# A change to a kernel

A Trainium2 kernel in raw Bass. Each change is traced through the code before it is run; then its result is given, and at the end why.

## The inputs

The reference program's inputs, by name, type and shape:

~~~text
L0_attn_hidden_states: float32 [4, 512, 512]
L0_attn_Wq: float32 [512, 2048]
L0_attn_Wk: float32 [512, 2048]
L0_attn_Wv: float32 [512, 2048]
L0_attn_Wo: float32 [2048, 512]
L0_attn_bo: float32 [512]
L0_ffn_gate_w: float32 [8, 512]
L0_ffn_gate_proj_w: float32 [8, 256, 512]
L0_ffn_up_proj_w: float32 [8, 256, 512]
L0_ffn_down_proj_w: float32 [8, 512, 256]
L0_c: float32 [4, 512]
L0_wmod: float32 [512, 3072]
L1_attn_W_in: float32 [1024, 512]
L1_attn_W_out: float32 [512, 1024]
L1_attn_A_theta: float32 [2, 512, 16]
L1_attn_B_real: float32 [2, 512, 16]
L1_attn_B_imag: float32 [2, 512, 16]
L1_attn_C_real: float32 [2, 512, 16]
L1_attn_C_imag: float32 [2, 512, 16]
L1_attn_norm_w: float32 [512]
L1_ffn_w_gate: float32 [512, 2048]
L1_ffn_w_up: float32 [512, 2048]
L1_ffn_w_down: float32 [2048, 512]
L1_c: float32 [4, 512]
L1_wmod: float32 [512, 3072]
~~~

## The kernel

This version passes the check below. Parts that the changes do not touch are left out, as marked.

~~~python
import math
from contextlib import ExitStack
import concourse.bass as bass
from concourse import mybir
F32 = mybir.dt.float32
F32R = mybir.dt.float32r
BF16 = mybir.dt.bfloat16
I32 = mybir.dt.int32
U32 = mybir.dt.uint32
ALU = mybir.AluOpType
ACT = mybir.ActivationFunctionType
AX_X = mybir.AxisListType.X
P = 128
NB = 4
S = 512
H = 512
NT = S // P
# ... lines 18 to 20 left out
GD = 4
# ... lines 22 to 27 left out
HI, LO = 0, 1
# ... lines 29 to 82 left out
def tail_of(stage, g, b):
    if stage == "C":
        return None
    if b > 0:
        return stage, g, b - 1
    if isinstance(g, int) and g == 0:
        return None
    return stage, g - 1, 3
# ... lines 91 to 123 left out
RING = plan_ring()
# ... lines 125 to 133 left out
    tail = tail_of(stage, g, b)
# ... lines 135 to 141 left out
def walk(eng, pro, step_a, front, slots, back, step_c, step_d, epi):
    def grouped(step, groups):
        for b in range(NB):
            step(0, b)
        with eng.Fori(1, groups - 1) as g:
            for b in range(NB):
                step(g, b)
        for b in range(NB):
            step(groups - 1, b)
    pro()
    grouped(step_a, GA)
    front()
    slots()
    back()
    for b in range(NB):
        step_c(b)
    grouped(step_d, GD)
    epi()
def build(nc, x_in, wa, wbe, wdn, winout, coef, cT, wmod0, wmod1, gwT, bo, norm_w, out, rows_d_):
    rows_d = nc.dram_tensor("mod_rows_d", (N_ROWS, NB, H), F32, kind="Internal").ap()
    hs_d = nc.dram_tensor("hs_d", (HS_ROWS, HP), F32, kind="Internal").ap()
    u_d = nc.dram_tensor("u_d", (SPARE + NB * S, H), F32, kind="Internal").ap()
    ws_d = nc.dram_tensor("ws_d", (GE, 2, 6, P, 512), F32, kind="Internal").ap()
    with ExitStack() as ctx:
        def sb(name, shape, dt=F32):
            return ctx.enter_context(nc.sbuf_tensor(name, shape, dt))
        def sem(name):
            return ctx.enter_context(nc.semaphore(name))
        x = sb("x", [P, NB * NT, H])
        stage = sb("stage", [P, 2, 1024])
        tmp = sb("tmp", [P, 2, S])
# ... lines 173 to 225 left out
        (hT, hF, (hg, hts, sgs, pps, at, tab, sm), (_, mst), (_, WB), (W1a, W2, _, W1b), (_, xw), (_, mw, prow), (_, x0),
         (_, h1), (_, dg)) = shared(
            [lambda a: a("hT", [P, 2, NC, NB * S], F32R), lambda a: a("hF", [P, NC, NB * S]), over_hT, over_lo, over_both,
# ... lines 229 to 232 left out
        def over_a(a):
            return (a("kt", [P, 2, 2, 256], F32R), a("vt", [P, 2, 2, 2, VW], F32R), a("qt", [P, 2, 2, S], F32R),
                    a("ot", [P, 2, 2, S], F32R), a("kvb", [P, 2, 2, P], F32R), a("rr", [P, 2, S]),
                    a("bor", [P, H]), a("colrow", [NB, H]), a("kvs", [P, 2, VW]))
        def over_ot(a):
            return a("before_num", [P, 5136]), a("num", [P, 2, S])
# ... lines 239 to 242 left out
        def over_c(a):
            return (a("M_", [P, 4096], F32R), a("crow", [P, H]), a("sqj", [P, S], BF16), a("yn", [P, NT, S]),
                    a("between_cmv", [P, 8224 - 4096 - 512 - 256 - 2048]), a("cmv", [P, len(STATS) * NT, 2]),
                    a("cst", [P, 4, len(STATS) * NT]), a("csum", [P, NB * NT]))
        def over_d(a):
            return (a("hh", [P, 4, S]), a("mx", [P, S]), a("fl", [P, 6, S], BF16), a("ad", [P, 4, 2, S], F32R))
        ((_, wm), (kt, vt, qt, ot, kvb, rr, bor, colrow, kvs), (_, num), h2, (_, yt, gbt), (M_, crow, sqj, yn, _, cmv, cst, csum),
         (hh, mx, fl, ad)) = shared([over_pro, over_a, over_ot, over_front, over_slots, over_c, over_d])
        hold3 = sb("hold3", [P, 9232])
        wkv = W1a[:, :].rearrange("p (s c n) -> p s c n", s=2, c=NC)
        wq = W1b[:, 0:2048].rearrange("p (s c n) -> p s c n", s=2, c=NC)
        wo = W1b[:, 2048:4096].rearrange("p (s c n) -> p s c n", s=2, c=2)
        esp = W2[:, :].rearrange("p (x s n) -> p x s n", x=2, s=2)
        M = M_[:, :].rearrange("p (s c n) -> p s c n", s=2, c=NC)
        gud = [w[:, :].rearrange("p (r s u c n) -> p r s u c n", r=2, s=2, u=2, c=NC) for w in (W1a, W1b)]
# ... lines 258 to 263 stand in the diff
            if len(shape) == 2:
                v = v.rearrange("p (a b) -> p a b", a=shape[0])
            elif len(shape) == 3:
                v = v.rearrange("p (a b c) -> p a b c", a=shape[0], b=shape[1])
            return v
        pmask, base, desc = scratch(0, NT + 1, 8), scratch(40, 8), scratch(48, 8)
# ... lines 270 to 291 left out
        bank = [ctx.enter_context(nc.psum_tensor(f"bank{i}", [P, 512], F32)) for i in range(8)]
        TAIL = bank[2:4]
        NN = [(5, 4), (7, 6)]
        RT = [TAIL[RING[("rt", 0)] % 2][:, 0:NT * 8]] + [bank[0][:, b * 64:b * 64 + NT * 8] for b in range(1, NB)]
        PF = [TAIL[RING[("pf", 0)] % 2][:, 0:(NT + 1) * 8]] + [bank[1][:, b * 64:b * 64 + (NT + 1) * 8] for b in range(1, NB)]
        KV = bank[4:6]
        YB = [6, 0, 5, 1, 7]
        MB = bank[4:8]
        def ln_bank(n):
            if ln_at(*C_LNS[0], 0) <= n <= ln_at(*C_LNS[3], 3):
                return bank[4]
# ... lines 303 to 329 left out
        ring_read = sem("ring_read")
        ring_done = sem("ring_done")
# ... lines 332 to 401 left out
        du_full = sem("d_up_full")
        d_silu = sem("d_silu_done")
        d_h = sem("d_h_done")
        d_abs = sem("d_abs_done")
        d_sp = sem("d_sparsify_chain")
        d_hi = sem("d_act_hi")
        d_lo = sem("d_act_lo")
        out_stored = sem("out_stored")
# ... lines 410 to 414 left out
        def _(sp):
# ... lines 416 to 457 left out
            def load_x_again(b):
# ... lines 459 to 461 left out
                else:
                    sp.wait_ge(ring_done, RING[("tail", "A", GA - 1, {2: 0, 3: 2}[b])] + NT)
                sp.dma_start(x0[:, X0_AT[b], :, :], x_in[b].rearrange("(t p) n -> p t n", p=P)) \
                    .then_inc(x0_loaded[X0_AT[b]], 16)
            def begin_sum(b):
# ... lines 467 to 469 left out
                sp.wait_ge(ring_done, RING[("tail", "A", GA - 1, b)] + NT)
                sp.dma_start(u_d[SPARE + b * S:SPARE + (b + 1) * S, :].rearrange("(t p) n -> p t n", p=P),
                             x[:, b * NT:(b + 1) * NT, :]).then_inc(ud_stored, 16)
            def load_expert(e):
                if e == 0:
                    sp.wait_ge(pj_full, 6 * NB * GA)
                    sp.wait_ge(ring_done, RING[("tail", *LAST_A)] + NT)
# ... lines 477 to 492 left out
            def pro():
# ... lines 494 to 501 left out
            def step_a(g, b):
# ... lines 503 to 549 left out
            def front():
# ... lines 551 to 556 left out
            def slots():
# ... lines 558 to 564 left out
            def back():
                for i in range(SLOTS - NY, SLOTS):
                    sp.wait_ge(us_done[i % NY], added(i))
                for b in range(NB):
                    sp.dma_start(x[:, b * NT:(b + 1) * NT, :],
                                 u_d[SPARE + b * S:SPARE + (b + 1) * S, :].rearrange("(t p) n -> p t n", p=P)) \
# ... lines 571 to 581 left out
            def step_c(b):
                if b > 0:
                    crow_load(b)
            def step_d(g, b):
                if b == 0:
                    wd_slice(g, 4)
                    wd_slice(g, 5)
                if b == 2 and not (isinstance(g, int) and g == GD - 1):
                    for j in range(4):
# ... lines 591 to 603 stand in the diff
        @block.tensor
        def _(pe):
            def mm3(o, lhs, rhs, start, stop, **kw):
                pe.matmul(o, lhs(HI), rhs(HI), start=start, stop=False, **kw)
                pe.matmul(o, lhs(HI), rhs(LO), start=False, stop=False, **kw)
                return pe.matmul(o, lhs(LO), rhs(HI), start=False, stop=stop, **kw)
            def hcol(c, b, t):
                return lambda s: hT[:, s, c, b * S + t * P:b * S + (t + 1) * P]
            def hrow(c, b):
                return lambda s: hT[:, s, c, b * S:(b + 1) * S]
            def ring_slot(n, par):
                if not (isinstance(n, int) and n < 2):
                    pe.wait_ge(ring_read, n - 1)
# ... lines 617 to 632 left out
            def ln_part(ln, i):
# ... lines 634 to 640 left out
                if t == 0:
                    pe.wait_ge(ring_read, n if k == 2 or b == 0 else n - 1)
# ... lines 643 to 645 left out
            def need_h(k, b):
                pe.wait_ge(ring_read if k == 1 else ring_done, ln_end(k, b))
            def rows_back_part(b, i):
# ... lines 649 to 655 left out
                ins = pe.transpose(o[:, c * P:(c + 1) * P], hF[:, c, b * S + t * P:b * S + (t + 1) * P], ident[:, :])
                if c == NC - 1:
                    ins.then_inc(ring_full, 1)
            def router_part(b, i):
# ... lines 660 to 665 left out
                ins = pe.matmul(RT[b][:, t * 8:(t + 1) * 8], hF[:, c, b * S + t * P:b * S + (t + 1) * P], gwr[:, c, :],
# ... lines 667 to 696 left out
            def mod_products(g, b, place):
                for i, use in mod_uses(g, b, place):
# ... lines 699 to 701 left out
                    else:
                        pe.wait_ge(ring_read, RING[("mod", i, "row")] + 1)
# ... lines 704 to 709 left out
            def pro():
# ... lines 711 to 713 left out
                for part in (SA, CA):
                    pe.wait_ge(wm_loaded[part], 16)
                    mod_product(bank[part], wm[:, part, :], 0).then_inc(mrow_full, 1)
                for part in (SA, CA):
                    pe.wait_ge(mrow_copied, part + 1)
                    mod_columns(bank[6 + part], prow[:, part, :]).then_inc(col_full, 1)
# ... lines 720 to 736 left out
            def tails(stage_, g, b):
# ... lines 738 to 740 left out
                n0 = ring_before(stage_, g, b)
                {"A": tail_a, "D": tail_d}[tail[0]](tail[1], tail[2], n0)
            def step_a(g, b):
# ... lines 744 to 830 left out
            def front():
# ... lines 832 to 850 left out
            def rows_transpose(i):
# ... lines 852 to 856 left out
                for c in range(NC):
                    last = pe.transpose(bank[4][:, c * MT:(c + 1) * MT], hg[:, i % 3, 3 + c * P:3 + (c + 1) * P], ident[:, :])
                last.then_inc(th_full, 1)
            def gate_up(i):
# ... lines 861 to 869 left out
                for c in range(NC):
                    last = mm3(bank[i % 2][:, :], lambda s, c=c: hts[:, i % 2, s, c, :], lambda s, c=c: w(s, c),
# ... lines 872 to 877 left out
            def act_transpose(i):
# ... lines 879 to 883 left out
                for k in range(2):
                    last = pe.transpose(bank[5][:, k * MT:(k + 1) * MT], pps[:, i % 2, k * P:(k + 1) * P], ident[:, :])
                last.then_inc(ta_full, 1)
            def down(i):
# ... lines 888 to 894 left out
                for k in range(2):
                    last = mm3(bank[6 + i % 2][:, :], lambda s, k=k: at[:, i % 2, s, k, :], lambda s, k=k: w(s, k),
                               k == 0, k == 1)
                last.then_inc(dn_full, 1)
            def slots():
# ... lines 900 to 909 left out
            def back():
                for half in range(2):
                    ln_transposes((2, 0), half)
            def step_c(b):
# ... lines 914 to 917 left out
                for t in range(NT):
                    n = NT * b + t
                    y, o = bank[YB[n % 5]], TAIL[t % 2]
                    if n >= 5:
                        pe.wait_ge(y_read, n - 4)
                    if n < 2:
                        pe.wait_ge(ring_read, ln_at(2, 0, 2 + n) + 1)
                    else:
                        pe.wait_ge(res_read, n - 1)
                    for c in range(NC):
                        if t == 0:
                            pe.wait_ge(ring_done, ln_at(2, b, c) + 1)
                        h = hcol(c, b, t)
                        for wl, wr in ((HI, HI), (HI, LO), (LO, HI)):
                            at_ends = c == 0 and (wl, wr) == (HI, HI), c == NC - 1 and wl == LO
                            product = pe.matmul(y[:, :], h(wl), M[:, wr, c, :], start=at_ends[0], stop=at_ends[1])
                            gated = pe.matmul(o[:, c * P:(c + 1) * P], h(wl), dg[:, b, wr, c, :],
                                              start=at_ends[0], stop=at_ends[1], skip_group_check=True)
                        if c == NC - 1:
                            product.then_inc(y_full, 1)
                            gated.then_inc(res_full, 1)
                        if c < 2:
                            ln_part(C_LNS[b], NT * t + 2 * c)
# ... lines 941 to 953 stand in the diff
                s = g * NB + b
                first = isinstance(g, int) and g == 0
                if first:
                    need_h(3, b)
                for r in range(4):
                    if first and b == 0 and r < 2:
# ... lines 960 to 962 left out
                    if not (first and b == 0 and r < 2):
                        pe.wait_ge(d_h, s * 4 + (r - 1))
                    for u, o, full in ((0, bank[r % 2], dg_full), (1, bank[4 + r % 2], du_full)):
                        for c in range(NC):
                            last = mm3(o[:, :], lambda h, c=c: gud[r // 2][:, r % 2, h, u, c, :], hrow(c, b),
# ... lines 968 to 975 left out
                tails("D", g, b)
            def epi():
                tail_d(GD - 1, 3, RING[("tail", "D", GD - 1, 3)])
            walk(pe, pro, step_a, front, slots, back, step_c, step_d, epi)
        @block.scalar
        def _(act):
            def load_row(stage_, g, b):
                kind = {"A": R_GA0, "D": R_GB1}[stage_]
                if b == 0 and isinstance(g, int) and g == (GA - 1 if stage_ == "A" else 0):
                    act.wait_ge(row_stored[kind], 16)
                if stage_ == "A":
                    if b >= 2:
                        act.wait_ge(ring_read, RING[("tail", "A", GA - 1, b - 2)] + NT)
                elif isinstance(g, int) and g == 0 and b < 2:
                    act.wait_ge(ring_read, RING[("tail", "A", GA - 1, b + 2)] + NT)
                elif b >= 2:
                    act.wait_ge(ring_read, ring_at(stage_, g, b - 2) + NT)
                elif isinstance(g, int):
                    act.wait_ge(ring_read, RING[("tail", stage_, g - 1, b + 2)] + NT)
                else:
                    act.wait_ge(ring_read, g * (NB * NT) + (RING[("tail", stage_, 1, b + 2)] - 2 * NB * NT + NT))
                act.dma_start(row[:, b % 2, :], rows_d[kind, b, :].partition_broadcast(P)) \
                    .then_inc(row_full[b % 2], 16)
            def wsplit(count, j, dst):
                act.wait_ge(stage_full[j % 2], count)
                act.activation(dst, stage[:, j % 2, :], ACT.Copy).then_inc(split_hi, 1)
# ... lines 1002 to 1007 left out
            def split_e(g, j):
                wsplit((g - 1) * 64 + 16 * (j // 2 + 5), j, esp[:, j % 2, HI, :])
            def split_d(g, j):
                w = (W1a, W1a, W1b, W1b)[j] if j < 4 else None
                dst = w[:, (j % 2) * 2048:(j % 2) * 2048 + 1024] if j < 4 else \
                    W2[:, (j - 4) * 1024:(j - 3) * 1024]
                wsplit(g * 48 + (8 * BASE_D + 16 * (j // 2 + 1)), j, dst)
            def ln_out(ln, half):
# ... lines 1016 to 1018 left out
                n0 = RING[("ln", k, b, half)]
                if k == 0:
                    act.wait_ge(col_done, 2)
                elif k == 1:
                    act.wait_ge(ring_done, RING[("mod", 8, "col")] + 1)
                if n0 > 0:
                    act.wait_ge(ring_read, n0)
                for i in range(2):
                    ln_out_chunk(ln, 2 * half + i)
            def ln_out_chunk(ln, c):
# ... lines 1029 to 1031 left out
                if k == 1:
                    act.activation(hF[:, c, b * S:(b + 1) * S], TAIL[n % 2][:, :], ACT.Identity,
                                   scale=modc[:, 1, 1, c, b:b + 1], bias=modc[:, 1, 0, c, b:b + 1]) \
                        .then_inc(ring_read, 1)
                    return
                if n >= 2:
                    act.wait_ge(ring_done, n - 1)
                act.activation(tmp[:, n % 2, :], ln_bank(n)[:, :], ACT.Identity,
                               scale=modc[:, k, 1, c, b:b + 1], bias=modc[:, k, 0, c, b:b + 1]) \
                    .then_inc(ring_read, 1)
                act.wait_ge(ring_read, n + 1)
                act.activation(hT[:, HI, c, b * S:(b + 1) * S], tmp[:, n % 2, :], ACT.Copy) \
# ... lines 1044 to 1055 left out
            def rows_out(b, half):
                n0 = RING[("hb", b, half)]
                act.wait_ge(ring_read, n0)
                for i in range(2):
                    act.wait_ge(ring_full, n0 + i + 1)
                    act.activation(xn_of(1, b)[:, 2 * half + i, :], TAIL[(n0 + i) % 2][:, :], ACT.Copy) \
                        .then_inc(ring_read, 1)
# ... lines 1063 to 1068 left out
            def pro():
# ... lines 1070 to 1086 left out
            def matrix_hi():
                for m in range(NC):
                    act.wait_ge(m_full, m + 1)
                    act.activation(M[:, HI, m, :], MB[m][:, :], ACT.Copy).then_inc(m_hi, 1)
            def out_hi(s, pair):
                act.wait_ge(o_num, s * 2 + (pair - 1))
                act.activation(ot[:, HI, pair, :], num[:, pair, :], ACT.Copy).then_inc(o_hi, 1)
            def num_out(s, pair):
# ... lines 1095 to 1099 left out
                act.activation(num[HD:P, pair, :], low[HD:P, :], ACT.Copy).then_inc(n_out, 1)
            def step_a(g, b):
# ... lines 1102 to 1141 left out
                for pair in range(2):
# ... lines 1143 to 1145 left out
                    act.activation(qt[:, HI, pair, :], bank[pair][:, :], ACT.Relu).then_inc(pj_hi, 1)
                    if pair == 0 and b == 3 and last:
                        rows_out(0, 1)
                    if pair == 0:
# ... lines 1150 to 1152 left out
                        for i in range(2):
                            act.activation(kvs[:, i, :], KV[i][:, VW:2 * VW], ACT.Copy).then_inc(kv_part, 1)
# ... lines 1155 to 1176 left out
            def front():
# ... lines 1178 to 1196 left out
            def slots():
                def rows_hi(i):
# ... lines 1199 to 1201 left out
                    act.activation(hts[:, i % 2, HI, :, :], bank[4][:, :].rearrange("p (c n) -> p c n", c=NC), ACT.Copy) \
                        .then_inc(th_hi, 1)
                def silu(i):
# ... lines 1205 to 1207 left out
                    act.activation(sgs[:, i % 2, :].rearrange("p (k n) -> p k n", k=2),
                                   bank[i % 2][:, :].rearrange("p (k u n) -> p k u n", k=2, u=2)[:, :, 0, :], ACT.Silu) \
                        .then_inc(s_silu, 1)
                def act_hi(i):
# ... lines 1212 to 1214 left out
                    act.activation(at[:, i % 2, HI, :, :], bank[5][:, 0:2 * MT].rearrange("p (k n) -> p k n", k=2), ACT.Copy) \
# ... lines 1216 to 1239 left out
            def back():
                act.wait_ge(dn_full, SLOTS)
                split_d(0, 0)
                split_d(0, 1)
                act.wait_ge(gcol_full, 16 * NB)
                for b in range(NB):
                    for c in range(NC):
                        act.activation(dg[:, b, HI, c, :], ident[:, :], ACT.Copy, scale=gcol[:, c, b:b + 1]) \
# ... lines 1248 to 1265 left out
            def step_c(b):
                for t in range(NT):
# ... lines 1268 to 1272 left out
                    act.activation(sqj[:, :], bank[YB[n % 5]][:, :], ACT.Square,
# ... lines 1274 to 1278 left out
                if b == 3:
                    act.wait_ge(res_full, NT * NB)
                    split_d(0, 2)
                    split_d(0, 3)
            def step_d(g, b):
                s = g * NB + b
                first = isinstance(g, int) and g == 0
                load_row("D", g, b)
                def absolute(r):
                    act.wait_ge(d_h, s * 4 + (r + 1))
# ... lines 1289 to 1293 left out
                    act.activation(ab4[:, r, :], hh[:, r, :], ACT.Abs).then_inc(d_abs, 1)
                for r in range(4):
# ... lines 1296 to 1298 left out
                        ln_out((3, 2), 1)
                    if first and b == 1 and r == 0:
                        ln_out((3, 3), 0)
                    act.wait_ge(dg_full, s * 4 + (r + 1))
                    if first and b == 0 and r == 0:
                        act.wait_ge(y_full, NT * NB)
# ... lines 1305 to 1310 stand in the diff
                    if first and b == 0 and r == 0:
                        ln_out((3, 1), 1)
                        ln_scaled(3, 2)
                    if first and b == 0 and r == 1:
                        ln_out((3, 2), 0)
                    if first and b == 0 and r == 2:
                        ln_scaled(3, 3)
                    if first and b == 1 and r == 0:
                        ln_out((3, 3), 1)
                        split_d(0, 4)
                        split_d(0, 5)
# ... lines 1322 to 1338 stand in the diff
            def link(ins, sem_, count):
                ins.then_inc(sem_, 1)
                dve.wait_ge(sem_, count)
            chain = {"ln": 0, "p": 0, "rt": 0}
            def seq(ins, which):
                chain[which] += 1
                link(ins, {"ln": ln_chain, "p": pchain, "rt": rt_chain}[which], chain[which])
            def take(n, par, after_act=False):
                if after_act:
                    dve.wait_ge(ring_read, n)
                dve.wait_ge(ring_full, n + 1)
                if not (isinstance(n, int) and n < 2):
                    dve.wait_ge(ring_done, n - 1)
# ... lines 1352 to 1360 left out
            def ln_stats(k, b, tiles):
                if 0 in tiles:
                    if k == 0:
                        dve.wait_ge(x_in_s[b], 16)
                    else:
                        dve.wait_ge(ring_done, RING[("tail", "A", GA - 1, b)] + NT)
# ... lines 1367 to 1381 left out
            def ln_apply(k, b):
# ... lines 1383 to 1385 left out
                for t in range(NT):
                    last = dve.tensor_scalar(xn_of(k, b)[:, t, :], x[:, b * NT + t, :], mv[:, t, 0:1], rstd[:, t:t + 1],
                                             ALU.subtract, ALU.mult)
# ... lines 1389 to 1406 left out
            def logits(b):
                copy = RT[b].rearrange("p (t e) -> p t e", t=NT)
                if b == 0:
                    n = RING[("rt", 0)]
                    dve.wait_ge(ring_read, n)
                    dve.wait_ge(ring_full, n + 1)
                    dve.tensor_copy(lg[:, :, :], copy).then_inc(ring_read, 1)
                    dve.wait_ge(ring_read, n + 1)
# ... lines 1415 to 1418 left out
                dve.tensor_tensor(lg[:, :, :], lg[:, :, :], m4[:, 0, :].unsqueeze(2).to_broadcast([P, NT, 8]),
                                  ALU.subtract).then_inc(rt_sub, 1)
            def choice(b):
                def wide(v):
                    return v.unsqueeze(2).to_broadcast([P, NT, 8])
                tt = dve.tensor_tensor
# ... lines 1425 to 1432 left out
                seq(tt(pe8[:, :, :], pe8[:, :, :], wide(m4[:, 1, :]), ALU.mult), "rt")
                for k in range(2):
                    seq(dve.tensor_reduce(vv[:, k, :], pe8[:, :, :], AX_X, ALU.max), "rt")
                    seq(tt(c8[:, :, :], pe8[:, :, :], wide(vv[:, k, :]), ALU.is_ge), "rt")
                    seq(tt(c8[:, :, :], c8[:, :, :], low, ALU.mult), "rt")
                    seq(dve.tensor_reduce(mm, c8[:, :, :], AX_X, ALU.max), "rt")
                    seq(tt(sel[:, k, :, :], low, wide(mm), ALU.is_equal), "rt")
# ... lines 1440 to 1442 left out
                tt(pmask[:, 0:NT, :], sel[:, 0, :, :], sel[:, 1, :, :], ALU.add).then_inc(pf_in, 1)
# ... lines 1444 to 1446 left out
            def positions(b):
                n = RING[("pf", 0)]
                if b == 0:
                    dve.wait_ge(ring_read, n)
# ... lines 1451 to 1454 left out
                if b == 0:
                    total.then_inc(ring_read, 1)
                    dve.wait_ge(ring_read, n + 1)
# ... lines 1458 to 1465 left out
            def slot_table():
                def one(v):
                    return v[0:1]
                tt = dve.tensor_tensor
# ... lines 1470 to 1492 left out
            def pro():
# ... lines 1494 to 1497 left out
                dve.memset(vt[:, :, LO, :, P:VW].bitcast(F32), 0.0).then_inc(aconst, 1)
# ... lines 1499 to 1501 left out
                for part in (SA, CA):
                    dve.wait_ge(mrow_full, part + 1)
                    dve.tensor_copy(prow[:, part, :], bank[part][0:NB, :]).then_inc(mrow_copied, 1)
# ... lines 1505 to 1511 left out
                for c in range(NC):
                    dve.wait_ge(h_hi, c + 1)
                    dve.tensor_tensor(hT[:, LO, c, 0:S], tmp[:, c % 2, :], hT[:, HI, c, 0:S].bitcast(F32),
                                      ALU.subtract).then_inc(ring_done, 1)
# ... lines 1516 to 1530 left out
            def mod_evac(g, b, place):
                for i, use in mod_uses(g, b, place):
                    n = RING[("mod", i, use)]
                    if use == "col":
                        take(n, n % 2, True)
                        dve.tensor_copy(tmp[:, n % 2, 0:16], TAIL[n % 2][:, 0:16]).then_inc(ring_read, 1)
# ... lines 1537 to 1540 left out
                    dve.wait_ge(ring_read, n)
                    dve.wait_ge(ring_full, n + 1)
                    dve.tensor_copy(mod_row[i], TAIL[n % 2][0:NB, :]).then_inc(ring_read, 1)
# ... lines 1544 to 1550 left out
            def tail_evac(stage_, g, b, t):
                tail = {"front": LAST_A, "end": ("D", GD - 1, 3)}[stage_] if stage_ in ("front", "end") \
                    else tail_of(stage_, g, b)
                if tail is None:
                    return
                n0 = RING[("tail", *tail)] if stage_ in ("front", "end") else ring_before(stage_, g, b)
                ts, tg, tb = tail
                key = RING[("tail", ts, tg if isinstance(tg, int) else 1, tb)]
                par = (key + t) % 2
                xt = x[:, tb * NT + t, :]
                if ts == "A" and not (isinstance(tg, int) and tg == GA - 1):
                    if t == 0:
                        dve.wait_ge(ring_read, n0)
                    dve.wait_ge(ring_full, n0 + (t + 1))
                    if isinstance(tg, int) and tg == 0 and tb < NB - 1:
                        if t == 0 and tb == 0:
                            dve.wait_ge(bo_loaded, 16)
                        dve.tensor_tensor(xt, TAIL[par][:, :], bor[:, :], ALU.add).then_inc(ring_read, 1)
                        return
                    if t == 0:
                        dve.wait_ge(acc_begun, 1)
                    dve.tensor_tensor(xt, TAIL[par][:, :], xt, ALU.add).then_inc(ring_read, 1)
                    return
                if t == 0:
                    dve.wait_ge(row_full[tb % 2], tg * 32 + ROW_LOADS[ts] + 16 * (tb // 2 + 1))
                take(n0 + t, par, t == 0)
                if ts == "A":
                    link(dve.tensor_tensor(tmp[:, par, :], TAIL[par][:, :], xt, ALU.add), sum_done, tb * NT + t + 1)
                    dve.tensor_tensor(tmp[:, par, :], tmp[:, par, :], row[:, tb % 2, :], ALU.mult) \
                        .then_inc(ring_read, 1)
                else:
                    dve.tensor_tensor(tmp[:, par, :], TAIL[par][:, :], row[:, tb % 2, :], ALU.mult) \
                        .then_inc(ring_read, 1)
# ... lines 1584 to 1596 left out
            def out_lo(s, pair):
                dve.wait_ge(o_hi, s * 2 + (pair - 1))
                dve.tensor_tensor(ot[:, LO, pair, :], num[:, pair, :], ot[:, HI, pair, :].bitcast(F32),
                                  ALU.subtract).then_inc(o_lo, 1)
            def step_a(g, b):
# ... lines 1602 to 1605 left out
                for t in range(NT):
# ... lines 1607 to 1609 left out
                    dve.tensor_tensor(vt[:, t % 2, LO, :, 0:P],
                                      bank[t % 2][:, 256:512].rearrange("p (a n) -> p a n", a=2),
                                      vt[:, t % 2, HI, :, 0:P].bitcast(F32), ALU.subtract).then_inc(pj_lo, 1)
# ... lines 1613 to 1637 left out
                for pair in range(2):
                    dve.wait_ge(pj_hi, s * 6 + (5 + pair))
                    dve.scalar_tensor_tensor(out=qt[:, LO, pair, :], in0=bank[pair][:, :], scalar=0.0,
                                             in1=qt[:, HI, pair, :].bitcast(F32), op0=ALU.max,
                                             op1=ALU.subtract).then_inc(pj_lo, 1)
# ... lines 1643 to 1664 left out
            def front():
# ... lines 1666 to 1686 left out
            def slots():
                def rows_lo(i):
                    dve.wait_ge(th_hi, i + 1)
                    dve.tensor_tensor(hts[:, i % 2, LO, :, :], bank[4][:, :].rearrange("p (c n) -> p c n", c=NC),
                                      hts[:, i % 2, HI, :, :].bitcast(F32), ALU.subtract).then_inc(th_lo, 1)
# ... lines 1692 to 1699 left out
                def act_lo(i):
                    dve.wait_ge(at_hi, i + 1)
                    dve.tensor_tensor(at[:, i % 2, LO, :, :], bank[5][:, 0:2 * MT].rearrange("p (k n) -> p k n", k=2),
                                      at[:, i % 2, HI, :, :].bitcast(F32), ALU.subtract).then_inc(at_lo, 1)
# ... lines 1704 to 1730 left out
            def diagonals():
                for b in range(NB):
                    for c in range(NC):
                        dve.wait_ge(dg_hi, b * NC + c + 1)
                        dve.scalar_tensor_tensor(out=dg[:, b, LO, c, :], in0=ident[:, :], scalar=gcol[:, c, b:b + 1],
                                                 in1=dg[:, b, HI, c, :].bitcast(F32), op0=ALU.mult,
                                                 op1=ALU.subtract).then_inc(dg_lo, 1)
            def c_stats(k, b):
                if k == 2:
                    dve.wait_ge(x_back[b], 16)
                else:
                    dve.wait_ge(c_add, 2 * (b + 1))
                    dve.wait_ge(p_add, 2 * (b + 1))
                col = column((k, b))
                for t in range(NT):
                    last = dve.bn_stats(st6[:, t, :], x[:, b * NT + t, :])
                seq(last, "ln")
                for t in range(NT):
                    last = dve.bn_aggr(cmv[:, col + t, :], st6[:, t, :])
                seq(last, "ln")
            def c_scales(*whats):
                lns = [w for w in whats if w[0] != "y"]
                lo, hi = column(whats[0]), column(whats[-1]) + NT
                mid = lo + NT * len(lns)
                v, r, a_ = (m[:, lo:hi] for m in (cve, crs, cna))
                if lns:
                    seq(dve.tensor_scalar(cve[:, lo:mid], cmv[:, lo:mid, 1], EPS, None, ALU.add), "ln")
                if mid < hi:
                    b = whats[-1][1]
                    dve.wait_ge(y_sq, NT * (b + 1))
                    seq(dve.tensor_scalar(cve[:, mid:hi], csum[:, NT * b:NT * (b + 1)], 1.0 / H, EPS_RMS,
                                          ALU.mult, ALU.add), "ln")
                seq(dve.tensor_scalar(r.bitcast(I32), v.bitcast(I32), -0.5, MAGIC, ALU.mult, ALU.add), "ln")
                for _ in range(3):
                    seq(dve.tensor_tensor(a_, v, r, ALU.mult), "ln")
                    seq(dve.scalar_tensor_tensor(out=a_, in0=a_, scalar=-0.5, in1=r, op0=ALU.mult, op1=ALU.mult), "ln")
                    seq(dve.scalar_tensor_tensor(out=r, in0=a_, scalar=1.5, in1=r, op0=ALU.add, op1=ALU.mult), "ln")
                if lns:
                    dve.scalar_tensor_tensor(out=cnm[:, lo:mid], in0=cmv[:, lo:mid, 0], scalar=-1.0, in1=crs[:, lo:mid],
                                             op0=ALU.mult, op1=ALU.mult).then_inc(c_scaled, len(lns))
            def matrix_lo():
                for m in range(NC):
                    dve.wait_ge(m_hi, m + 1)
                    dve.tensor_tensor(M[:, LO, m, :], MB[m][:, :], M[:, HI, m, :].bitcast(F32),
                                      ALU.subtract).then_inc(m_lo, 1)
            def back():
                diagonals()
                c_stats(2, 0)
                c_scales((2, 0))
                c_stats(2, 1)
                c_scales((2, 1))
# ... lines 1782 to 1785 left out
            def normed(b, tiles):
                dve.wait_ge(crow_full, 16 * (b + 1))
                col = column(("y", b))
                for t in tiles:
                    n = NT * b + t
                    dve.scalar_tensor_tensor(out=yn[:, t, :], in0=bank[YB[n % 5]][:, :],
                                             scalar=crs[:, col + t:col + t + 1], in1=crow[:, :], op0=ALU.mult,
                                             op1=ALU.mult).then_inc(y_read, 1)
            def add_normed(b, t):
                n = NT * b + t
                dve.wait_ge(y_read, n + 1)
                dve.tensor_tensor(x[:, n, :], x[:, n, :], yn[:, t, :], ALU.add).then_inc(c_add, 1)
            def step_c(b):
                if b == 0:
                    c_stats(2, 2)
                    gated(0, 0)
                    c_stats(2, 3)
                    gated(0, 1)
                    c_scales((2, 2), (2, 3))
# ... lines 1805 to 1807 left out
                c_scales(*([(3, b - 2)] if b > 1 else []), ("y", b - 1))
# ... lines 1809 to 1811 left out
                add_normed(b - 1, 2)
                gated(b, 1)
                add_normed(b - 1, 3)
                c_stats(3, b - 1)
                gated(b, 2)
                gated(b, 3)
            def step_d(g, b):
                s = g * NB + b
                opening = isinstance(g, int) and g == 0 and b == 0
# ... lines 1821 to 1836 stand in the diff
                    ins.then_inc(d_sp, 1)
                def after(k):
                    dve.wait_ge(d_sp, s * NSP + k)
# ... lines 1840 to 1861 stand in the diff
                op(tt(ft, fs, c01, ALU.add))
# ... lines 1863 to 1883 stand in the diff
            def lo_part(dst, src, hi):
                return pool.tensor_tensor(dst, src, hi.bitcast(F32), ALU.subtract)
            def wsplit(n, j, lo, hi):
                pool.wait_ge(split_hi, n + 1)
                if not (isinstance(n, int) and n == 0):
                    pool.wait_ge(split_done, n)
                lo_part(lo, stage[:, j % 2, :], hi).then_inc(split_done, 1)
# ... lines 1891 to 1894 left out
            def split_e(g, j):
                wsplit(split_e_at(g, j), j, esp[:, j % 2, LO, :], esp[:, j % 2, HI, :])
            def split_d(g, j):
                n = split_d_at(g, j)
                if j < 4:
                    w, at = (W1a, W1a, W1b, W1b)[j], (j % 2) * 2048
                    wsplit(n, j, w[:, at + 1024:at + 2048], w[:, at:at + 1024])
                else:
                    at = (j - 4) * 1024
                    wsplit(n, j, W2[:, 2048 + at:2048 + at + 1024], W2[:, at:at + 1024])
            def passed(n, count=1):
                pool.wait_ge(ring_done, n)
                pool.wait_ge(ring_read, n + count)
                pool.memset(mark[:, 0:1], 0.0).then_inc(ring_done, count)
            def passed_rows(b):
                passed(RING[("hb", b, 0)], NT)
            def ln_out(ln, half):
# ... lines 1912 to 1914 left out
                for i in range(2):
# ... lines 1916 to 1921 left out
                    hs = slice(b * S, (b + 1) * S)
                    lo_part(hT[:, LO, c, hs], tmp[:, n % 2, :], hT[:, HI, c, hs]).then_inc(ring_done, 1)
            def add_tail(tail, n0):
                ts, tg, tb = tail
                key = RING[("tail", ts, tg if isinstance(tg, int) else 1, tb)]
                for t in range(NT):
                    if ts == "A" and not (isinstance(tg, int) and tg == GA - 1):
                        pool.wait_ge(ring_done, n0 + t)
                        pool.wait_ge(ring_read, n0 + (t + 1))
                        pool.tensor_tensor(mark[:, 2:3], mark[:, 0:1], mark[:, 1:2], ALU.add).then_inc(ring_done, 1)
                        continue
                    pool.wait_ge(ring_read, n0 + t + 1)
                    xt = x[:, tb * NT + t, :]
                    if ts == "A":
                        pool.wait_ge(x0_loaded[X0_AT[tb]], X0_COUNT[tb])
                        pool.tensor_tensor(xt, x0[:, X0_AT[tb], t, :], tmp[:, (key + t) % 2, :], ALU.add) \
                            .then_inc(ring_done, 1)
                        continue
                    pool.tensor_tensor(xt, xt, tmp[:, (key + t) % 2, :], ALU.add).then_inc(ring_done, 1)
            def tails(stage_, g, b):
                tail = tail_of(stage_, g, b)
                if tail:
                    add_tail(tail, ring_before(stage_, g, b))
            def pro():
# ... lines 1946 to 1968 left out
            def gate(v):
                sign = prow[:, SIGN, :]
                chained(pool.tensor_scalar(sign, v, 0.0, 2.0, ALU.is_ge, ALU.mult))
# ... lines 1972 to 1975 left out
            def mod_out(g, b, place):
                for i, use in mod_uses(g, b, place):
                    n = RING[("mod", i, use)]
                    layer, part = MOD_PARTS[i]
                    pool.wait_ge(ring_read, n + 1)
                    if use == "col":
                        k, sc = 2 * layer + COL_KIND[layer, part] // 2, COL_KIND[layer, part] % 2
                        pool.tensor_scalar(modc[:, k, sc, :, :],
                                           tmp[:, n % 2, 0:16].rearrange("p (c b) -> p c b", c=NC),
                                           float(sc), None, ALU.add).then_inc(ring_done, 1)
                    else:
                        pool.memset(mark[:, i:i + 1], 0.0).then_inc(ring_done, 1)
            def mod_rows(g, b):
                for i in MOD_FINISH[b]:
                    kind, v = ROW_KIND[MOD_PARTS[i]], mod_row[i]
                    pool.wait_ge(ring_done, RING[("mod", i, "col" if MOD_PARTS[i] in COL_KIND else "row")] + 1)
# ... lines 1992 to 2013 left out
            def step_a(g, b):
# ... lines 2015 to 2047 left out
            def front():
# ... lines 2049 to 2052 left out
                add_tail(LAST_A, RING[("tail", *LAST_A)])
# ... lines 2054 to 2060 left out
            def slots():
# ... lines 2062 to 2093 left out
            def back():
                split_d(0, 0)
                split_d(0, 1)
                ln_out((2, 0), 0)
                ln_out((2, 0), 1)
            def add_normed(b, t):
                n = NT * b + t
                pool.wait_ge(y_read, n + 1)
                pool.tensor_tensor(x[:, n, :], x[:, n, :], yn[:, t, :], ALU.add).then_inc(p_add, 1)
            def ln_chunk(ln, c):
# ... lines 2104 to 2106 left out
                hs = slice(b * S, (b + 1) * S)
                lo_part(hT[:, LO, c, hs], tmp[:, n % 2, :], hT[:, HI, c, hs]).then_inc(ring_done, 1)
            def step_c(b):
                ln_chunk(C_LNS[b], 0)
                if b > 0:
                    add_normed(b - 1, 0)
                    add_normed(b - 1, 1)
                for c in range(1, NC):
                    ln_chunk(C_LNS[b], c)
                if b == 3:
                    split_d(0, 2)
                    split_d(0, 3)
            def step_d(g, b):
                s = g * NB + b
                first = isinstance(g, int) and g == 0
                if b == 3 and not (isinstance(g, int) and g == GD - 1):
                    for j in range(4):
                        split_d(g + 1, j)
                if first and b == 0:
                    ln_out((3, 1), 0)
                    add_normed(3, 0)
                    add_normed(3, 1)
# ... lines 2129 to 2131 left out
                if first and b == 1:
                    ln_out((3, 3), 0)
                    ln_out((3, 3), 1)
                    split_d(0, 4)
                    split_d(0, 5)
                tails("D", g, b)
                for r in range(4):
# ... lines 2139 to 2151 stand in the diff
    from concourse.bass_utils import run_bass_kernel_spmd as run
    a = {k: np.asarray(v) for k, v in inputs.items()}
    def chunks(w):
        return w.reshape(-1, P, w.shape[-1]).transpose(1, 0, 2)
    gw_ = 256
    wk, wv, wq = (chunks(a[f"L0_attn_W{n}"]).reshape(P, NC, GA, gw_) for n in "kvq")
# ... lines 2158 to 2165 left out
    def cols(w):
        return w.reshape(NC, P, GD, P, 4).transpose(2, 1, 4, 0, 3)
    gud_ = np.stack([cols(a["L1_ffn_w_gate"]), cols(a["L1_ffn_w_up"])], axis=3).reshape(GD, P, 4, 1024)
    dnd_ = a["L1_ffn_w_down"].reshape(GD, P, 4, H).reshape(GD, P, 2, 1024)
# ... lines 2170 to 2184 left out
    out = nc.dram_tensor("out", (NB, S, H), F32, kind="ExternalOutput").ap()
# ... lines 2186 to 2189 left out
~~~

## The check

Each version is built for the chip and then run in the instruction-level simulator with its race detector on. The run must end, and the outputs must be finite and agree with the reference within bounds. A version can fail by a data race, a semaphore race, a deadlock, NaN or inf, wrong values, a read of memory that it has not written, or a refusal by the build. The simulator fills memory that was never written with NaN and refuses most reads of bytes that still belong to an earlier tile.

## Change 1, to the kernel above

~~~diff
--- before.py
+++ after.py
@@ -258,6 +258,10 @@
         wdd = W2[:, :].rearrange("p (s r n) -> p s r n", s=2, r=4)
         cve, crs, cna, cnm = (cst[:, i, :] for i in range(4))
         hb = [xnb[:, :].rearrange("p (t n) -> p t n", t=NT), h1[:, :, :], h2[:, 0, :, :], h2[:, 1, :, :]]
+        def act_rows(g, b, r, h):
+            if isinstance(g, int) and (g, b) == (GD - 1, NB - 1):
+                return hT[:, h, r, 0:S]
+            return ad[:, r, h, :]
         def scratch(at_, *shape):
             size = math.prod(shape)
             v = stage[:, 1, at_:at_ + size]
@@ -591,13 +595,18 @@
                         wd_slice(g + 1, j)
                 if isinstance(g, int) and g == GD - 1 and b >= 1:
                     store(b - 1)
+            def store_tile(t):
+                sp.wait_ge(ring_done, RING[("tail", "D", GD - 1, NB - 1)] + t + 1)
+                n = (NB - 1) * NT + t
+                sp.dma_start(out[NB - 1, t * P:(t + 1) * P, :], x[:, n, :]).then_inc(out_stored, 16)
             def store(b):
                 sp.wait_ge(ring_done, RING[("tail", "D", GD - 1, b)] + NT)
                 sp.dma_start(out[b].rearrange("(t p) n -> p t n", p=P),
                              x[:, b * NT:(b + 1) * NT, :]).then_inc(out_stored, 16)
             def epi():
-                store(3)
-                sp.wait_ge(out_stored, 16 * NB)
+                for t in range(NT):
+                    store_tile(t)
+                sp.wait_ge(out_stored, 16 * (NB - 1 + NT))
                 for stored in row_stored:
                     sp.wait_ge(stored, 16)
             walk(sp, pro, step_a, front, slots, back, step_c, step_d, epi)
@@ -941,13 +950,17 @@
                             ln_part(C_LNS[b], NT * t + 2 * c + 1)
             def tail_d(g, b, n0):
                 s = g * NB + b
-                pe.wait_ge(d_lo, s * 4 + 4)
+                ends = isinstance(g, int) and (g, b) == (GD - 1, NB - 1)
+                if not ends:
+                    pe.wait_ge(d_lo, s * 4 + 4)
                 if b == 0:
                     pe.wait_ge(split_done, split_d_at(g, 5) + 1)
                 for t in range(NT):
                     o = ring_slot(n0 + t, par_of("D", g, b, t))
                     for r in range(4):
-                        last = mm3(o[:, :], lambda h, r=r: ad[:, r, h, t * P:(t + 1) * P],
+                        if ends and t == 0:
+                            pe.wait_ge(d_lo, s * 4 + (r + 1))
+                        last = mm3(o[:, :], lambda h, r=r: act_rows(g, b, r, h)[:, t * P:(t + 1) * P],
                                    lambda h, r=r: wdd[:, h, r, :], r == 0, r == 3)
                     last.then_inc(ring_full, 1)
             def step_d(g, b):
@@ -1305,6 +1318,8 @@
                     if not (first and b == 0):
                         act.wait_ge(d_lo, s * 4 + (r - 3))
                     act.activation(hh[:, r, :], bank[r % 2][:, :], ACT.Silu).then_inc(d_silu, 1)
+                    if b == 1 and not first and r < 2:
+                        split_d(g, 4 + r)
                     if b == 3 and not (isinstance(g, int) and g == GD - 1):
                         act.wait_ge(du_full, s * 4 + (r + 1))
                         split_d(g + 1, r)
@@ -1322,17 +1337,15 @@
                     if r > 0:
                         absolute(r - 1)
                 absolute(3)
-                if tail_of("D", g, b):
+                ends = isinstance(g, int) and (g, b) == (GD - 1, NB - 1)
+                if tail_of("D", g, b) and not ends:
                     act.wait_ge(ring_full, ring_before("D", g, b) + NT)
                 if first and b == 0:
                     act.wait_ge(c_add, 2 * NB)
                     act.wait_ge(p_add, 2 * NB)
                 for r in range(4):
                     act.wait_ge(d_sp, s * NSP + (NSP - 3 + r))
-                    act.activation(ad[:, r, HI, :], hh[:, r, :], ACT.Copy).then_inc(d_hi, 1)
-                if b == 0 and not first:
-                    split_d(g, 4)
-                    split_d(g, 5)
+                    act.activation(act_rows(g, b, r, HI), hh[:, r, :], ACT.Copy).then_inc(d_hi, 1)
             walk(act, pro, step_a, front, slots, back, step_c, step_d, lambda: None)
         @block.vector
         def _(dve):
@@ -1821,16 +1834,7 @@
                 if opening:
                     c_scales((3, 2), ("y", 3))
                     normed(3, range(NT))
-                for r in range(4):
-                    dve.wait_ge(du_full, s * 4 + (r + 1))
-                    dve.wait_ge(d_silu, s * 4 + (r + 1))
-                    dve.tensor_tensor(hh[:, r, :], hh[:, r, :], bank[4 + r % 2][:, :], ALU.mult).then_inc(d_h, 1)
-                    if opening and r == 0:
-                        add_normed(3, 2)
-                        add_normed(3, 3)
-                        c_stats(3, 3)
-                    if opening and r == 1:
-                        c_scales((3, 3))
+                ends = isinstance(g, int) and (g, b) == (GD - 1, NB - 1)
                 done = [0]
                 def op(ins):
                     done[0] += 1
@@ -1840,22 +1844,41 @@
                 c01, c23, fa, fb, fs, ft = (fl[:, i, :] for i in range(6))
                 a = [ab4[:, r, :] for r in range(4)]
                 tt = dve.tensor_tensor
-                dve.wait_ge(d_abs, s * 4 + 2)
-                op(tt(c01, a[0], a[1], ALU.is_ge))
-                op(tt(mx[:, :], a[0], a[1], ALU.max))
-                tail_evac("D", g, b, 0)
-                op(tt(a[0], a[0], a[1], ALU.min))
+                def first_pair():
+                    dve.wait_ge(d_abs, s * 4 + 2)
+                    op(tt(c01, a[0], a[1], ALU.is_ge))
+                    op(tt(mx[:, :], a[0], a[1], ALU.max))
+                    if not ends:
+                        tail_evac("D", g, b, 0)
+                    op(tt(a[0], a[0], a[1], ALU.min))
+                for r in range(4):
+                    dve.wait_ge(du_full, s * 4 + (r + 1))
+                    dve.wait_ge(d_silu, s * 4 + (r + 1))
+                    dve.tensor_tensor(hh[:, r, :], hh[:, r, :], bank[4 + r % 2][:, :], ALU.mult).then_inc(d_h, 1)
+                    if ends and r == 2:
+                        first_pair()
+                    if opening and r == 0:
+                        add_normed(3, 2)
+                        add_normed(3, 3)
+                        c_stats(3, 3)
+                    if opening and r == 1:
+                        c_scales((3, 3))
+                if not ends:
+                    first_pair()
                 dve.wait_ge(d_abs, s * 4 + 4)
                 op(tt(c23, a[2], a[3], ALU.is_ge))
                 after(4)
                 op(tt(a[1], a[2], a[3], ALU.max))
-                tail_evac("D", g, b, 1)
+                if not ends:
+                    tail_evac("D", g, b, 1)
                 op(tt(a[2], a[2], a[3], ALU.min))
+                if ends:
+                    tail_evac("D", g, b, 0)
                 after(5)
                 op(tt(fb, a[0], a[1], ALU.is_ge))
                 after(6)
                 op(tt(fa, mx[:, :], a[2], ALU.is_ge))
-                tail_evac("D", g, b, 2)
+                tail_evac("D", g, b, 1 if ends else 2)
                 after(8)
                 op(tt(fs, fa, fb, ALU.add))
                 after(9)
@@ -1863,21 +1886,30 @@
                 op(tt(fa, fs, c01, ALU.subtract))
                 op(tt(fb, fs, c23, ALU.subtract))
                 op(tt(fs, fs, c23, ALU.add))
-                tail_evac("D", g, b, 3)
+                tail_evac("D", g, b, 2 if ends else 3)
+                def last_lo(r):
+                    dve.wait_ge(d_hi, s * 4 + (r + 1))
+                    dve.tensor_tensor(act_rows(g, b, r, LO), hh[:, r, :], act_rows(g, b, r, HI).bitcast(F32),
+                                      ALU.subtract).then_inc(d_lo, 1)
                 for r, (flag, bound, cmp) in enumerate(((ft, 2.0, ALU.is_ge), (fa, 1.0, ALU.is_ge),
                                                         (fb, 0.0, ALU.is_le), (fs, 1.0, ALU.is_le))):
                     after(10 + r)
                     op(dve.scalar_tensor_tensor(out=hh[:, r, :], in0=flag, scalar=bound, in1=hh[:, r, :],
                                                 op0=cmp, op1=ALU.mult))
+                    if ends and r >= 1:
+                        last_lo(r - 1)
                 assert done[0] == NSP
-                if isinstance(g, int) and g == GD - 1 and b == NB - 1:
-                    for r in range(4):
-                        dve.wait_ge(d_hi, s * 4 + (r + 1))
-                        dve.tensor_tensor(ad[:, r, LO, :], hh[:, r, :], ad[:, r, HI, :].bitcast(F32),
-                                          ALU.subtract).then_inc(d_lo, 1)
+                if ends:
+                    last_lo(3)
+                    tail_evac("D", g, b, 3)
             def epi():
                 for t in range(NT):
                     tail_evac("end", GD - 1, 3, t)
+                    n0 = RING[("tail", "D", GD - 1, NB - 1)]
+                    xt = x[:, (NB - 1) * NT + t, :]
+                    dve.wait_ge(ring_read, n0 + t + 1)
+                    dve.wait_ge(ring_done, n0 + t)
+                    dve.tensor_tensor(xt, xt, tmp[:, (n0 + t) % 2, :], ALU.add).then_inc(ring_done, 1)
             walk(dve, pro, step_a, front, slots, back, step_c, step_d, epi)
         @block.gpsimd
         def _(pool):
@@ -2139,13 +2171,11 @@
                     if isinstance(g, int) and g == GD - 1 and b == NB - 1:
                         break
                     pool.wait_ge(d_hi, s * 4 + (r + 1))
-                    lo_part(ad[:, r, LO, :], hh[:, r, :], ad[:, r, HI, :]).then_inc(d_lo, 1)
+                    lo_part(act_rows(g, b, r, LO), hh[:, r, :], act_rows(g, b, r, HI)).then_inc(d_lo, 1)
                 if b == 0 and not first:
                     split_d(g, 4)
                     split_d(g, 5)
-            def epi():
-                add_tail(("D", GD - 1, 3), RING[("tail", "D", GD - 1, 3)])
-            walk(pool, pro, step_a, front, slots, back, step_c, step_d, epi)
+            walk(pool, pro, step_a, front, slots, back, step_c, step_d, lambda: None)
 def kernel(**inputs):
     import numpy as np
     import concourse.bacc as bacc
~~~

### Trace

1. Hunks in order.
 - `act_rows` names `hT[:, h, r, 0:S]` for step (3,3) and `ad` elsewhere.
 - SP: `store(3)` becomes four `store_tile`; `out_stored` total 16*(4-1+4)=112.
 - PE `tail_d`: for (3,3) the `d_lo` wait goes per row r at t=0, with operands from `act_rows`.
 - ACT: `split_d(g,4)` and `split_d(g,5)` move from the end of b==0 to b==1, r=0,1. At the end the `ring_full` wait is skipped and copies go to `act_rows`.
 - DVE: at the end `first_pair` runs inside the r loop, tail evacuations shift later, `last_lo` interleaves, and `epi` adds into `x`.
 - Pool: destination renamed, `epi` removed.

2. `act_rows` operands. `hT` is F32R `[P,2,NC,NB*S]`, NC=4 by `chunks` of H=512, so r=0..3 fits and each slice is [128,512], like `ad[:, r, h, :]`. `hT` HI is already written by ACT Copy, its LO part by `tensor_tensor` with `.bitcast(F32)`, and it feeds PE. `walk` passes GD-1 as an int to the last group and a register inside the loop, so `ends` holds only for (3,3).

3. Does anything still read `hT[..., 0:S]` at (3,3)? Those columns are read by `hrow(c, 0)`, last in step (3,0), s=12. Step (3,3), s=15, reads 1536:2048. ACT writes after `act.wait_ge(d_sp, s * NSP + (NSP - 3 + r))`, by which time ACT has passed `dg_full` 15*4+4. The Trainium skill states that matmuls complete in program order, so the s=12 reads are over. DVE's LO write sits behind `d_hi` as well. `hT` must live through (3,0), so no buffer used throughout D can share its bytes.

4. The skipped wait `ring_full, ring_before + NT` kept `ad` intact while `tail_d(3,2)` reads it. At (3,3) neither ACT nor DVE writes `ad`, and pool breaks out of its loop, so nothing needs that wait there.

5. DVE op numbering. Order stays c01=1, mx=2, min=3, c23=4, a1=5, a2=6, fb=7, fa=8, fs=9, ft=10, fa=11, fb=12, fs=13, then four products 14..17. The waits `after(4)`, (5), (6), (8), (9), (10+r) still name the same producers, and ACT's NSP-3+r with NSP=17 gives 14..17.

6. Can `first_pair` at r==2 deadlock? It needs `d_abs` 62. ACT runs `absolute(1)` in its r=2 trip, after silu 2, which needs `dg_full` 63. PE's r=2 waits `d_h` 61, already given, and `absolute(1)` waits `d_h` 62, given by DVE's r=1. DVE has also given 63 before `first_pair`, so PE's r=3 (`d_h` 62) moves too. Lines inside `absolute` are left out, but are unchanged. Op 3, which overwrites a[0], is still issued after ops 1 and 2, as before the change; a[2], a[3] are untouched until `d_abs` 64.

7. `last_lo`. After op 15 comes `last_lo(0)`, waiting `d_hi` 61, which ACT gives after op 14. The last is after op 17. It reads `hh[r]` through `d_sp` → ACT → `d_hi`, a semaphore path that also covers the DVE's own write. ACT needs nothing from the later DVE work, so there is no cycle. PE row r waits `d_lo` 60+r+1 at t=0; for t=1..3 all four have been seen. `d_lo` has pool increments up to 60 and DVE's after: ACT's silu waits up to `s*4` = 60 by r=3 before any final `d_hi`, so the two incrementers do not mix.

8. Tail evacuations at (3,3). Let the end tail start at n0; tail (3,2) has n0-4..n0-1. PE issues `tail_d(3,2)` after its gate loop with `d_lo` 60, from pool in (3,2). PE needs `ring_read` n-1 per slot, so it makes two tiles before evacuation is required, and DVE evacuates 0, 1, 2, then 3 after `last_lo(3)`. End tail t=0 needs `ring_read` n0-1, met by the first three. Pool adds each from `ring_read`, giving `take` its `ring_done`. Nothing in that chain waits for the end tail.

9. DVE `epi`. t=0: `take` needs `ring_done` n0-1; the product goes to `tmp[:, par]`, par=(n0+t)%2, equal to the add's index. Then `ring_read` n0+1 (own product complete) and `ring_done` n0 (all pool adds complete), then x tile 12. t=3 waits n0+4 and n0+3 and writes tile 15. Batch 3 was last written by pool in (3,0), below n0. Could DVE's increments meet SP's `store(2)` wait of n0? They begin only after n0 is reached, so values n0+1..n0+4 are DVE's alone.

10. Stores. `store(0..2)` run at b=1..3; four tiles follow, each waiting n0+t+1 and moving [128,512] on both sides. 7*16=112 equals the wait, and only that complete total is tested.

11. Moved splits. The risk is W2 being overwritten under `tail_d(g-1,3)`, which PE runs in (g,0). ACT still executes `ring_full, ring_before("D", g, 0) + NT` at (g,0) before reaching (g,1), so HI is safe; pool's LO follows `split_hi`. The `split_hi` order stays 0..3 at (g-1,3), 4, 5 at (g,1), then g+1 at (g,3).

12. Does pool, parked at the end of (g,0) on `split_hi`, starve ACT? ACT at (g,1) r=0 needs `d_lo` s*4-3, r=1 needs s*4-2; pool issued all four of (g,0) before its split. PE r=0,1 there wait only `d_h` s*4-1 and s*4, from (g,0). `load_row` waits the evacuation of (g-1,3), done in DVE's (g,0), whose `ring_done` comes from pool's `tails`, ahead of the split. PE's `tail_d(g,0)` waits `split_done` after its gate loop in (g,1), so ACT's two trips come first. SP fills the slices at (g,0); `wd_slice` bodies are left out, but their next calls come at b==2, after the splits can finish.

13. Pool's removed `epi` carried only the adds now made by DVE; nothing else waits on it.

14. No fault was met. The riskiest new access is the write of `hT[:, HI, r, 0:S]` without the `ring_full` wait, closed by ACT's `dg_full` wait of (3,3) plus in-order matmul completion. The second is pool's earlier wait on a later ACT split, closed by the loop order in step 12. The forecast is a pass, with some doubt left by unseen lines around `absolute` and `wd_slice`.

Verdict before the run: it passes the check (chance of passing: 87 in 100).

### Result

The version passed the check. It also gave the right result on a Trainium2 chip.

## Why change 1 passed

A near version failed with a semaphore race:

~~~text
SemaphoreRace: SP (I-477) waits for semaphore $137 ring_done >= 286, which can be met by Pool (I-18458) (incremented it to 283), Pool (I-18460) (incremented it to 284), Pool (I-18462) (incremented it to 285), Pool (I-18464) (incremented it to 286) and also by Pool (I-18458) (incremented it to 283), Pool (I-18460) (incremented it to 284), Pool (I-18462) (incremented it to 285), DVE (I-16407) (incremented it to 287): on hardware the wait may pass after either.
~~~

From that version to this one:

~~~diff
--- before.py
+++ after.py
@@ -1909,4 +1909,5 @@
                     xt = x[:, (NB - 1) * NT + t, :]
                     dve.wait_ge(ring_read, n0 + t + 1)
+                    dve.wait_ge(ring_done, n0 + t)
                     dve.tensor_tensor(xt, xt, tmp[:, (n0 + t) % 2, :], ALU.add).then_inc(ring_done, 1)
             walk(dve, pro, step_a, front, slots, back, step_c, step_d, epi)
~~~

The tightest place is the shared count `ring_done`. Pool's adds for batch 2's tail raise it to 283, 284, 285 and 286, so n0 = 286. SP's `store(2)` waits for `RING[("tail", "D", GD - 1, b)] + NT`, which is also 286. DVE's `epi` now increments the same semaphore.

In the near version its first add waited only for `ring_read` 287 and, through `take`, for `dve.wait_ge(ring_done, n - 1)`, that is 285. Pool's fourth add could still be open. The message names exactly that pair: 286 met by Pool I-18464, or by three Pool increments plus DVE I-16407. `store(2)` could then send out tile 11 before Pool's add had landed.

`dve.wait_ge(ring_done, n0 + t)` asks for 286 at t=0, so all four Pool increments precede DVE's. At t=1..3 it asks for 287, 288 and 289, DVE's own earlier counts. The message gives the fault: the wait was open to two different sets of increments, and on hardware it may pass after either. In the kernel before the change, Pool's `epi` made these adds, so its own queue issued them after batch 2's.

The trace in hindsight. The forecast was right. Step 9 decided it: it asked whether DVE's increments could meet the wait of `store(2)` and closed that with the `ring_done` wait for n0, the one line the near version lacks. Recounted: `d_h` 61 to 63, `d_abs` 62, `d_lo` 60, NSP 17, 7*16 = 112, and the `ring_read` n0-1 wait for the end tail all agree with the code. Step 14 ranked the `hT` write and Pool's parked split above the `ring_done` handover, where the near version in fact broke. Steps 6 and 12 rested partly on the left-out bodies of `absolute` and `wd_slice`; the pass settles those doubts for this version, and the right chip result agrees.

To carry over. When adds that increment a shared counting semaphore move from one engine to another, check that the new engine's first increment is ordered after the old engine's last one, or after the earlier waits that it could otherwise help to meet, since an earlier waiter such as a store may otherwise be met by the wrong set.
